# A change to a kernel

A Trainium2 kernel in raw Bass. Each change is traced through the code before it is run; then its result is given, and at the end why.

## The inputs

The reference program's inputs, by name, type and shape:

~~~text
x: float32 [2048, 64]
adj: int32 [2048, 2048]
L0_gnn_W: float32 [64, 64]
L0_gnn_a: float32 [128, 1]
L1_gnn_W: float32 [64, 64]
L1_gnn_a: float32 [128, 1]
L2_gnn_W: float32 [2, 64, 64]
L2_gnn_lin_w: float32 [2, 128, 32]
L2_gnn_lin_b: float32 [2, 32]
L2_gnn_attn: float32 [2, 32, 1]
L2_gnn_mlp_w: float32 [192, 64]
L2_gnn_mlp_b: float32 [64]
L3_gnn_w_k: float32 [64, 8]
L3_gnn_w_q: float32 [64, 8]
~~~

## The kernel

This version passes the check below. Parts that the changes do not touch are left out, as marked.

~~~python
import math
from contextlib import ExitStack
import concourse.bass as bass
from concourse import mybir
P = 128
N = 2048
F = 64
NB = N // P
CH = 1024
NCH = N // CH
CB = CH // P
HB = CB // 2
BANK = 512
U = 4
GAT = 4
# ... lines 16 to 24 left out
FIX = GAT
# ... lines 26 to 31 left out
CONST = {}
_at = 0
for _name, _width in (("ident", P), ("center", P), ("half", 2), ("lwT", 2 * P), ("atv", 2), ("lbv", 2),
                      ("av", GAT * 2), ("pick", 2), ("wt", GAT * 2 * (F + 2)), ("win", WIN), ("wTt", GAT * P)):
# ... lines 36 to 39 left out
LATE = {"mw": (0, 3 * P), "wkq": (3 * P, 4 * EMB), "mb": (3 * P + 4 * EMB, 1),
        "restore": (3 * P + 4 * EMB + 1, P)}
LATE_WIDTH = 4 * P + 4 * EMB + 1
def program(nc, xT_d, cst_d, late_d, adjT_d, out_d):
# ... lines 44 to 47 left out
    with ctx:
# ... lines 49 to 52 left out
        def sem(name):
            return ctx.enter_context(nc.semaphore(name))
# ... lines 55 to 67 left out
        def const(name):
            if name in LATE:
                at, width = LATE[name]
                return late[:, at:at + width]
            at, width = CONST[name]
            return cst[:, at:at + width]
        ident, center, pick = const("ident"), const("center"), const("pick")
        wt = const("wt").rearrange("p (l k) -> p l k", l=GAT)
        wt4 = const("wt").rearrange("p (l h f) -> p l h f", l=GAT, h=2)
        half = const("half")
# ... lines 78 to 80 left out
        wTt = const("wTt")[0:F].rearrange("p (l k) -> p l k", l=GAT)
        av = const("av")[0:F].rearrange("p (l t) -> p l t", l=GAT)
# ... lines 83 to 95 left out
        hq = sb("hq", [P, NCH, BANK])
# ... lines 97 to 107 left out
        sq = sb("sq", [P, NCH, BANK])
# ... lines 109 to 125 left out
        nvs = sb("nvs", [P, GAT])
        nvb = sb("nvb", [P, GAT])
# ... lines 128 to 131 left out
        ff = sb("ff", [P, NB])
# ... lines 133 to 143 left out
        sT = sq[:, 1, :]
        seed = sb("seed", [P, 2])
        cg = h0
        Y = [t[:] for t in Wh]
        recB = [hq[:, c, :] for c in range(NCH)]
        z = [sS[:], sq[:, 0, :]]
        X = [ps(f"X{k}", [P, CH]) for k in range(2)]
        PROD = [ps(f"PROD{k}", [P, BANK]) for k in range(2)]
        S = ps("S", [P, BANK])
        M = ps("M", [P, BANK])
        EA = [M, S]
        EB = PROD
# ... lines 156 to 172 left out
        d_psum = sem("d_psum")
        sq_ready = sem("sq_ready")
        g_ready = sem("g_ready")
        h_ready = sem("h_ready")
        var_psum = sem("var_psum")
# ... lines 178 to 215 left out
        rec_psum = sem("rec_psum")
        om_ready = sem("om_ready")
        t_ready = sem("t_ready")
        rp_ready = sem("rp_ready")
        e_ready = sem("e_ready")
        mlp_psum = sem("mlp_psum")
        c2_psum = sem("c2_psum")
        cg_ready = sem("cg_ready")
        sq2_ready = sem("sq2_ready")
# ... lines 225 to 230 stand in the diff
        top_scores = sem("top_scores")
        top_read = sem("top_read")
        part_scores = sem("part_scores")
        part_read = sem("part_read")
        m3_ready = sem("m3_ready")
        mrow_psum = sem("mrow_psum")
        mrow_ready = sem("mrow_ready")
        s_ready = sem("s_ready")
        a_masked = sem("a_masked")
# ... lines 240 to 252 left out
        PART = [M, S, PROD[1]]
# ... lines 254 to 260 left out
        def back(n):
            return PROD[0][:] if n == 0 else (X[0][:, BANK:CH], M[:])[n % 2]
# ... lines 263 to 277 left out
        def blocks(c, hh):
            return slice(CB * c + HB * hh, CB * c + HB * (hh + 1))
        def bank(c, hh):
            return (EA, EB)[hh][c]
        def shift_bank(l, q):
            if l == 0 and q >= 2:
                return (PROD[1], M)[q - 2][:]
            return X[q // 2][:, (q % 2) * BANK:(q % 2 + 1) * BANK]
        def row_bank(n, hh):
            if n < NCH:
                return bank(n % 2, hh)
            return (X[1][:, 0:BANK] if n % 2 == 0 else M, EB[n % 2])[hh]
        def slot(n):
            return stage[:, SLOT_OF[n], :] if SLOT_OF[n] < 8 else aB[:, CH:N].bitcast(i32)
        def uses(n):
            return sum(1 for m in range(n + 1) if SLOT_OF[m] == SLOT_OF[n])
        def by_dve(n):
            return n < NB and n % 3 == 0
        def copies_by_dve(n):
            return sum(1 for m in range(n + 1) if by_dve(m))
        def copies_by_act(n):
            return sum(1 for m in range(n + 1) if not by_dve(m))
        def centred(n):
            return EA[n % 2] if n >= 6 else EB[n % 2]
        def sums_of(n):
            return EB[n % 2] if n >= 6 else EA[n % 2]
        def feat(hh):
            return slice(F * hh, F * (hh + 1))
        def cols(c):
            return slice(c * CH, (c + 1) * CH)
        def half_cols(c, hh):
            return slice(c * CH + hh * BANK, c * CH + (hh + 1) * BANK)
        @block.sync
        def _(sp):
            sp.dma_start(cst[:, 0:FIRST], cst_d[:, 0:FIRST]).then_inc(ld_c, 16)
            sp.dma_start(x[:], xT_d.rearrange("c p n -> p c n")).then_inc(ld_x, 16)
# ... lines 314 to 329 left out
        def _(pool):
# ... lines 331 to 341 left out
            def inverse_root(dst, src):
                n_root[0] += 1
                pool.wait_ge(var_ready, n_root[0])
                pool.tensor_tensor(dst, src, mhalf[:], ALU.pow).then_inc(r_ready, 1)
            def below_one(c):
                pool.tensor_scalar(xq[:, c, :], x[:, c, :], -1.0, None, ALU.add).then_inc(xq_ready, 1)
            def mix_terms(c):
                pool.wait_ge(h0_ready, c + 1)
                pool.tensor_scalar(xq[:, c, :], h0[:, c, :], SLOPE, -(1 - SLOPE), ALU.mult, ALU.add).then_inc(xq_ready, 1)
# ... lines 351 to 358 left out
            for lf in (1, 2):
                for c in range(NCH):
                    inverse_root(part_of(rr, c), part_of(var, c))
                    if lf == 1:
                        pool.wait_ge(x_new, c + 1)
                        below_one(c)
            for c in range(NCH):
                mix_terms(c)
            pool.wait_ge(reachsq_ready, 1)
# ... lines 368 to 373 stand in the diff
            act.wait_ge(consts, N_C)
            act.activation(seed[:, 0:1], lnS[:], ACT.Square)
            def square(n):
                act.wait_ge(d_psum, n + 1)
                act.activation(sq[:, n % 2, :], centred(n)[:], ACT.Square).then_inc(sq_ready, 1)
            def w_row(n):
                act.wait_ge(wrow_psum, n + 1)
                act.activation(row3[:], EB[n % 2][:].bitcast(bf16)[0:PARTS, :], ACT.Copy).then_inc(wrow_ready, 1)
            def w_broadcast(n):
                c = n % 2
                act.wait_ge(wB_psum, n + 1)
                for hh in range(2):
                    act.activation(wB[:, half_cols(c, hh)], row_bank(n, hh)[:], ACT.Copy).then_inc(wB_ready, 1)
            def shift_rows(l, lo, hi):
                act.wait_ge(nv_param, 1 + l // 3)
                for q in range(lo, hi):
                    act.wait_ge(nv_psum, 4 * l + q + 1)
                    act.activation(aB[:, q * BANK:(q + 1) * BANK], shift_bank(l, q),
                                   ACT.Identity, bias=nvb[:, l:l + 1], scale=nvs[:, l:l + 1]).then_inc(nv_ready, 1)
# ... lines 393 to 402 left out
            def sum_copy(l, c):
                act.wait_ge(p_free, (NCH * l + c + 1) * NB // 2)
                act.activation(sS[:], S[:], ACT.Copy).then_inc(s_copied, 1)
                act.wait_ge(prod_done, NCH * l + c + 1)
                act.activation(pS, PROD[c][:], ACT.Copy).then_inc(p_copied, 1)
            def elu_exp(l, c):
# ... lines 409 to 416 left out
                if l < 2:
                    ins = act.activation(eo, om, ACT.Exp)
                else:
                    ins = act.activation(eo, om, ACT.Exp, bias=lnS[:, 0:1])
                ins.then_inc(e_ready, 1)
            def feature_squares():
                act.wait_ge(h0_ready, NCH)
                act.activation(g[:].rearrange("p c n -> p (c n)"), Wh[0][:].rearrange("p b f -> p (b f)"),
                               ACT.Square).then_inc(wsquare_ready, 1)
            def centred_copy(c):
                act.wait_ge(c2_psum, c + 1)
                act.activation(cg[:, c, :], EA[c][:], ACT.Copy).then_inc(cg_ready, 1)
                act.activation(sq[:, c, :], EA[c][:], ACT.Square).then_inc(sq2_ready, 1)
            def kq_rows(c):
                act.wait_ge(kT_psum, c + 1)
# ... lines 432 to 437 stand in the diff
                b, part = n % NB, cols(n // NB)
                act.wait_ge(adj_ready, n + 1)
                act.activation(adj[:, b, part], nadj[:, b, part], ACT.Identity, bias=1.0,
                               saturate=False).then_inc(adj8_act, 1)
            adjacency8(1)
            adjacency8(2)
            w_row(0)
            w_broadcast(0)
# ... lines 446 to 452 left out
            for l in range(GAT):
# ... lines 454 to 473 left out
                for k in range(NB):
# ... lines 475 to 481 left out
                    if k == 11 and l == 3:
                        square(2 * GAT - 2)
# ... lines 484 to 493 left out
            def max_rows(c):
                act.wait_ge(mrow_psum, c + 1)
                act.activation(KQ[KPAD:KROWS, c, 0, :], PROD[1][:].bitcast(bf16)[KPAD:KROWS, :], ACT.Copy).then_inc(mrow_ready, 1)
# ... lines 497 to 499 left out
            def totals_copy(c):
# ... lines 501 to 503 left out
                act.activation(sT, PROD[c][:], ACT.Copy).then_inc(rowsum_ready, 1)
            def reciprocal_copy(c):
                act.wait_ge(rowrec_psum, c + 1)
                act.activation(recB[c], (M, X[0])[c][:, 0:BANK], ACT.Copy).then_inc(recB_ready, 1)
            def turned(n):
                act.wait_ge(zT_psum, n + 1)
                q, c = n // NCH, n % NCH
                new = Y[q % 2][:, CB * c:CB * (c + 1), :].rearrange("p (h b) f -> p b h f", h=2)
                act.activation(new, back(n).rearrange("p (b h f) -> p b h f", b=HB, h=2),
                               ACT.Copy).then_inc(y_ready, 1)
# ... lines 514 to 520 stand in the diff
                if k == LOW_AT + 2:
                    max_rows(1)
            for k in range(NB):
                attention(NB + k)
                if k == 2:
                    totals_copy(0)
                if k == 8:
                    reciprocal_copy(0)
                if k == 14:
# ... lines 530 to 535 left out
        def _(pe):
            pe.wait_ge(consts, N_C)
            pe.wait_ge(ld_c, 16)
            for l in range(2):
# ... lines 540 to 542 left out
                last = pe.matmul(X[0][:, 8 + l:9 + l], lbv[:, l:l + 1].broadcast_to([32, P]), atv[:, l:l + 1],
                                 start=True, stop=True)
            last.then_inc(pe_prep, 1)
            def repeat(bank_of, count):
                for _ in range(count):
                    pe.matmul(bank_of[:, 0:BANK], bigI[:], nadj[:, 0, 0:BANK], start=True, stop=True)
            def centre(n):
                out = EB[n % 2][:]
                if n < 2:
                    pe.matmul(out, center, x[:, n, :], start=True, stop=True).then_inc(d_psum, 1)
                elif n % 2 == 0:
                    pe.wait_ge(p_copied, n - 1)
                    pe.wait_ge(x_new, n - 1)
                    pe.matmul(out, center, x[:, 0, :], start=True, stop=True).then_inc(d_psum, 1)
                else:
                    pe.wait_ge(rp_ready, n - 1)
                    pe.matmul(out, center, rp, start=False, stop=False)
                    pe.wait_ge(e_ready, n - 1)
                    pe.matmul(out, center, eo, start=False, stop=True).then_inc(d_psum, 1)
            def centre_old(n):
                pe.wait_ge(p_copied, n - 1)
                pe.wait_ge(xq_ready, n - 1)
                pe.matmul(EB[n % 2][:], center, xq[:, n % 2, :], start=True, stop=False)
            def column_sums(out, c, at):
                for bb in range(HB):
                    last = pe.matmul(out[:, at + 2 * bb:at + 2 * bb + 2], sq[:, c, bb * P:(bb + 1) * P], half,
                                     start=True, stop=True)
                return last
            def variances(n):
                pe.wait_ge(sq_ready, n + 1)
                column_sums(sums_of(n), n % 2, 300).then_inc(var_psum, 1)
            def features(n):
                lf, c = n // 2, n % 2
                src = g if lf < 3 else h1
                if lf < 3:
                    pe.wait_ge(g_ready, n + 1)
                    pe.wait_ge(var_ready, n + 1)
                else:
                    pe.wait_ge(h_ready, c + 1)
                width = 2 * (F + 2)
                for bb in range(HB):
                    last = pe.matmul(bank(c, bb // 2)[:, (bb % 2) * width:(bb % 2 + 1) * width],
                                     src[:, c, bb * P:(bb + 1) * P], wt[:, lf, :], start=True, stop=True)
                last.then_inc(wh_psum, 1)
            def w_rows(n):
                c = n % 2
                pe.wait_ge(w3_ready, n + 1)
                for b in range(CB):
                    last = pe.transpose(EB[c][:].bitcast(bf16)[0:PARTS, b * P:(b + 1) * P], w3[:, CB * c + b, :], identb[:])
# ... lines 592 to 598 left out
            def root_broadcast(c):
                pe.wait_ge(wB_ready, 2 * (4 + c + 1))
                for b in range(CB):
                    hh, bb = b // HB, b % HB
                    col = rr[:, CB * c + b:CB * c + b + 1].broadcast_to([P, F])
                    last = pe.matmul(EB[c][feat(hh), bb * P:(bb + 1) * P], col, ident, start=True, stop=True)
                last.then_inc(rb_psum, 1)
            def reach_row():
                pe.wait_ge(vext_ready, 1)
                pe.wait_ge(p_copied, 5)
                pe.transpose(PROD[0][0:2, 0:P], vext[:], ident).then_inc(vrow_psum, 1)
            def reach_spread():
                pe.wait_ge(diag_ready, 1)
                pe.matmul(PROD[0][:, 0:2], onef2[:], diag2[:], start=True, stop=True).then_inc(range_psum, 1)
            def early_levels(l, lo, hi):
                pe.wait_ge(level_ready, 2 * l)
                pe.wait_ge(wh_ready, 2 * (2 * l + 1))
                for jb in range(lo, hi):
                    for q in range(4):
                        pe.matmul(M[WIN * q:WIN * (q + 1), :], level[:, jb, :],
                                  adj[:, jb, q * BANK:(q + 1) * BANK], start=jb == 0, stop=False)
            def top_levels(l):
                pe.wait_ge(level_ready, 2 * l + 1)
                pe.wait_ge(wB_ready, 2 * (2 * l + 1))
                for jb in range(CB if l else 0, NB):
                    if l == 0:
                        chunk_levels(0, jb)
                        continue
                    for q in range(4):
                        last = pe.matmul(M[WIN * q:WIN * (q + 1), :], level[:, jb, :],
                                         adj[:, jb, q * BANK:(q + 1) * BANK], start=jb == 0, stop=jb == NB - 1)
# ... lines 630 to 633 left out
                elif l:
                    repeat(X[0], 4)
                else:
                    for hh in range(2):
                        repeat(X[1][:, hh * BANK:(hh + 1) * BANK], 1)
                shift_products(l, 0, 4 if l else 2)
            def chunk_levels(c, jb):
                if by_dve(NB * c + jb):
                    pe.wait_ge(adj8_dve, copies_by_dve(NB * c + jb))
                else:
                    pe.wait_ge(adj8_act, copies_by_act(NB * c + jb))
                for q in range(2 * c, 2 * c + 2):
                    last = pe.matmul(M[WIN * q:WIN * (q + 1), :], level[:, jb, :],
                                     adj[:, jb, q * BANK:(q + 1) * BANK], start=jb == 0, stop=jb == NB - 1)
                if jb == NB - 1:
                    last.then_inc(top_psum, 1)
            def shift_products(l, lo, hi):
# ... lines 651 to 653 left out
                for q in range(lo, hi):
                    rows = slice(WIN * q, WIN * (q + 1))
# ... lines 656 to 664 left out
            def products(l, c, k):
                t = NB * (NCH * l + c) + k
                pe.wait_ge(p_ready, t + 1)
                for hh in range(2):
                    last = pe.matmul(PROD[c][feat(hh), :], Wh[l % 2][:, k, :], prob[:, t % U, hh * BANK:(hh + 1) * BANK],
# ... lines 670 to 674 left out
            def sums(l, c, k):
# ... lines 676 to 683 left out
                for strip in range(4):
                    tile, hh = t - 1 + strip // 2, strip % 2
                    src = acc[c] if tile == t - 1 and k - 1 in added(c_all) else prob[:, tile % U, :]
                    last = pe.matmul(S[32 * strip:32 * strip + 32, :], onesf[:, 0:32],
                                     src[:, hh * BANK:(hh + 1) * BANK], start=k == first_sum(c_all),
                                     stop=k == NB - 1)
                last.then_inc(p_free, 1)
            def total(l, c):
                pe.wait_ge(s_copied, NCH * l + c + 1)
                for bb in range(HB):
                    last = pe.matmul(EA[c][:, 2 * bb:2 * bb + 2], sS[:, bb * P:(bb + 1) * P], pick, start=True, stop=True)
                last.then_inc(sum_psum, 1)
            def reciprocal_rows(l, c):
                pe.wait_ge(rec_ready, NCH * l + c + 1)
                for bb in range(HB):
                    for hh in range(2):
                        col = rec8[:, 2 * bb + hh:2 * bb + hh + 1].broadcast_to([P, F])
                        last = pe.matmul(EA[c][feat(hh), bb * P:(bb + 1) * P], col, ident, start=True, stop=True)
                last.then_inc(rec_psum, 1)
            def mlp(c):
                n = NCH * 3 + c
                pe.wait_ge(ld_late, 16)
                pe.wait_ge(p_copied, n + 1)
                for k, src in enumerate((h0, h1)):
                    pe.matmul(EB[c][:], mw[:, k, :], src[:, c, :], start=k == 0, stop=False)
                pe.wait_ge(t_ready, n + 1)
                pe.matmul(EB[c][:], mw[:, 2, :], tb, start=False, stop=False)
                pe.wait_ge(e_ready, n + 1)
                pe.matmul(EB[c][:], mw[:, 2, :], eo, start=False, stop=True).then_inc(mlp_psum, 1)
            def centre_mlp(c):
                pe.wait_ge(x_new, 2 * 2 + c + 1)
                pe.matmul(EA[c][:], center, x[:, c, :], start=True, stop=True).then_inc(d_psum, 1)
            def centre_again(c):
                pe.wait_ge(g_ready, 6 + c + 1)
                pe.matmul(EA[c][:], center, g[:, c, :], start=True, stop=True).then_inc(c2_psum, 1)
            def keys(c):
                pe.wait_ge(var_ready, 7 + 2 * c)
                pe.wait_ge(cg_ready, c + 1)
                pe.wait_ge(sq2_ready, c + 1)
                column_sums(EB[c], c, 0)
                for bb in range(HB):
                    last = pe.matmul(EB[c][:, 16 + bb * 4 * EMB:16 + (bb + 1) * 4 * EMB],
                                     cg[:, c, bb * P:(bb + 1) * P], wkq, start=True, stop=True)
                last.then_inc(kq_psum, 1)
            def first_turn(c):
                for bb in range(HB):
                    last = pe.transpose(M[:, bb * P:(bb + 1) * P], cg[:, c, bb * P:(bb + 1) * P], ident)
                last.then_inc(y0_psum, 1)
            def key_rows(c):
                pe.wait_ge(kst_ready, c + 1)
                for t, st in ((1, Qst), (0, Kst)):
                    for b in range(CB):
# ... lines 736 to 743 left out
            for l in range(GAT):
# ... lines 745 to 750 left out
            pe.matmul(X[1][:, 0:FIX], onesf[0:F, 0:1].broadcast_to([F, P]), wsq[:], start=True,
# ... lines 752 to 757 left out
            for l in range(GAT):
# ... lines 759 to 761 left out
                repeat(M, 17 if l else 8)
# ... lines 763 to 768 left out
                for c in range(NCH):
                    for p in range(NB // 2):
# ... lines 771 to 780 left out
                        if l == 0 and c == 0:
# ... lines 782 to 789 left out
                            for jb in range(4 + k if p else 2, 6 + k if p < 6 else 0):
                                chunk_levels(1, jb)
# ... lines 792 to 826 left out
                        else:
# ... lines 828 to 831 left out
                            if p == 5:
                                variances(6)
                                centre_again(0)
                            if p == 6:
                                keys(0)
                if l == 3:
                    repeat(X[0], 2)
# ... lines 839 to 841 left out
                if l < 2:
# ... lines 843 to 850 left out
                    repeat(X[0], 2)
                if l == 2:
# ... lines 853 to 856 left out
                    repeat(X[0], 4)
            def key_block(c, t, b, side=slice(0, P)):
                return slice(0, KPAD), c, t, slice(b * P + side.start, b * P + side.stop)
            def top_score(s):
                cs, b = s // CB, s % CB
                if s >= 2:
                    pe.wait_ge(top_read, s - 1)
                for hh in range(2):
                    last = pe.matmul(X[s % 2][:, hh * BANK:(hh + 1) * BANK], KQ[key_block(0, 0, b)],
                                     KQ[0:KPAD, cs, 1, hh * BANK:(hh + 1) * BANK], start=True, stop=True)
                last.then_inc(top_scores, 1)
            def part_score(h):
                b, q = h // 4, h % 4
                if h >= 3:
                    pe.wait_ge(part_read, h - 2)
                for side in range(2):
                    last = pe.matmul(PART[h % 3][feat(side), :], KQ[key_block(1, 0, b, feat(side))],
                                     KQ[0:KPAD, q // 2, 1, (q % 2) * BANK:(q % 2 + 1) * BANK], start=True, stop=True)
                last.then_inc(part_scores, 1)
            def max_rows(c):
                pe.wait_ge(m3_ready, c + 1)
# ... lines 878 to 896 stand in the diff
                                         KQ[0:KROWS, jb // CB, 1, (jb % CB) * P + F * side:(jb % CB) * P + F * (side + 1)],
                                         KQ[0:KROWS, c, 0, hh * BANK:(hh + 1) * BANK], start=not by_product(s), stop=True,
                                         skip_group_check=True)
                last.then_inc(s_ready, 1)
            def propagate(out, c, src, jb):
                for hh in range(2):
                    last = pe.matmul(out[feat(hh), :], src[:, jb, :], kept(c, jb)[:, hh * BANK:(hh + 1) * BANK],
                                     start=jb == 0, stop=jb == NB - 1)
                return last
            def absorb(s):
# ... lines 907 to 909 left out
                last = propagate(PROD[s // NB], s // NB, Y[1], s % NB)
                if s % NB == NB - 1:
                    last.then_inc(q_psum, 1)
            def row_totals(c):
                pe.wait_ge(rowsum_ready, c + 1)
                for bb in range(HB):
                    last = pe.matmul((M, X[0])[c][:, 2 * bb:2 * bb + 2], sT[:, bb * P:(bb + 1) * P],
                                     ident[:, F - 1::F], start=True, stop=True)
                last.then_inc(rowsum_psum, 1)
            def spread_totals(c):
                pe.wait_ge(rowrec_ready, c + 1)
                for b in range(CB):
                    hh, bb = b % 2, b // 2
                    col = rec8[:, b:b + 1].broadcast_to([P, F])
                    last = pe.matmul((M, X[0])[c][feat(hh), bb * P:(bb + 1) * P], col, ident, start=True, stop=True)
                last.then_inc(rowrec_psum, 1)
            def turn(n):
# ... lines 927 to 929 left out
                for bb in range(HB):
                    rows = z[n % 2][:, bb * P:(bb + 1) * P]
                    if n < NCH:
                        last = pe.matmul(back(n)[:, bb * P:(bb + 1) * P], rows, restore, start=True, stop=True)
                    else:
                        last = pe.transpose(back(n)[:, bb * P:(bb + 1) * P], rows, ident)
                last.then_inc(zT_psum, 1)
                if n < NCH:
                    if n:
                        pe.wait_ge(x_restored, n)
                    pe.matmul(S[:], restore, z[n], start=True, stop=True).then_inc(restored_psum, 1)
            key_rows(0)
            mlp(1)
            pe.wait_ge(kT_ready, 2)
# ... lines 944 to 969 stand in the diff
                if s + 2 < 2 * NB:
                    score(s + 2)
                for h in range(EARLY + A_ROUND * s, min(EARLY + A_ROUND * (s + 1), 4 * CB)):
                    part_score(h)
                if s == LOW_AT + 1:
                    max_rows(1)
                if s:
                    absorb(s - 1)
# ... lines 978 to 984 left out
            for q in range(1, 4):
                for c in range(NCH):
                    n = NCH * q + c
                    for jb in range(NB):
                        if c == 0 and jb == 0:
# ... lines 990 to 992 left out
                        if c == 0 and jb == CB:
                            pe.wait_ge(y_ready, n)
                        if c == 1 and jb == 0:
                            pe.wait_ge(z_ready, n - 2)
                        last = propagate(PROD[c] if q % 2 == 0 else X[1][:, c * BANK:(c + 1) * BANK], c, Y[(q + 1) % 2], jb)
                        if q == 1 and c == 0:
                            if jb == 1:
                                row_totals(1)
                            if jb == 3:
                                spread_totals(1)
                        if jb == (6 if q == 1 else 3) and n - 1 < 3 * NCH and (c == 0):
                            turn(n - 1)
                        if jb == 4 and c == 1 and q < 3:
# ... lines 1006 to 1008 left out
        def _(dve):
            steps = [0]
            def link(ins):
                steps[0] += 1
                ins.then_inc(dve_step, 1)
                dve.wait_ge(dve_step, steps[0])
            def signal(ins, s, value):
                ins.then_inc(s, 1)
                dve.wait_ge(s, value)
            def bcast(t, n):
                return t.unsqueeze(2).broadcast_to([P, t.shape[1], n])
            def split(src, dst):
                link(dve.tensor_copy(dst[0], src))
                link(dve.tensor_tensor(r1[:], src, dst[0], ALU.subtract))
                link(dve.tensor_copy(dst[1], r1[:]))
# ... lines 1024 to 1030 stand in the diff
                dve.wait_ge(var_psum, n + 1)
                dve.tensor_scalar(var[:, CB * c:CB * (c + 1)].rearrange("p (h b) -> p h b", h=2),
                                  sums_of(n)[:, 300:300 + CB].rearrange("p (b h) -> p h b", h=2), 1.0 / F, 1e-5,
                                  ALU.mult, ALU.add).then_inc(var_ready, 1)
            def quarter(t, c, i):
                return t[:, CB * c:CB * (c + 1)].rearrange("p (h i b) -> p h i b", h=2, i=2)[:, :, i, :]
            def feature_block(n, i):
                return bank(n % 2, i)[:, 0:4 * (F + 2)].rearrange("p (b h f) -> p h b f", b=2, h=2)
            def features(n):
# ... lines 1040 to 1044 left out
                for i in range(2):
                    raw = feature_block(n, i)[:, :, :, F:F + 2]
                    if lf < 3:
                        scale = quarter(rr, c, i).unsqueeze(3).broadcast_to([P, 2, 2, 2])
                        link(dve.tensor_tensor(dst[:, :, i, :, :], raw, scale, ALU.mult))
                    else:
                        link(dve.tensor_copy(dst[:, :, i, :, :], raw))
            def feature_rows(n, i):
# ... lines 1053 to 1055 left out
                if lf < 3:
                    scale = quarter(rr, c, i).unsqueeze(3).broadcast_to([P, 2, 2, F])
                    ins = dve.tensor_tensor(dst, raw, scale, ALU.mult)
                else:
                    ins = dve.tensor_copy(dst, raw)
                ins.then_inc(wh_ready, 1)
            def row_parts(n):
                lf, c = n // 2, n % 2
                u = uv[lf % 2][:, CB * c:CB * (c + 1), 0]
                if lf < 2:
                    link(dve.tensor_scalar(wS[:], u, -(1 - SLOPE), None, ALU.mult))
                else:
                    link(dve.tensor_scalar(wS[:], u, cb[:, lf - 2:lf - 1], -(1 - SLOPE), ALU.add, ALU.mult))
                signal(split(wS[:], [w3[:, CB * c:CB * (c + 1), k] for k in range(PARTS)]), w3_ready, n + 1)
            def value_levels(l):
# ... lines 1071 to 1073 left out
                dve.tensor_scalar(v8[par][:], v, 1 - SLOPE, None, ALU.mult)
                dve.tensor_scalar(v2[par][:], v, SLOPE, None, ALU.mult)
            def block_levels(l, lo, hi):
                v = uv[l % 2][:, lo:hi, 1]
                link(dve.scalar_tensor_tensor(gridz[:, lo:hi, :], v.unsqueeze(2).broadcast_to([P, hi - lo, WIN]),
                                              istep[:, l:l + 1], win.unsqueeze(1).broadcast_to([P, hi - lo, WIN]),
                                              ALU.mult, ALU.add))
# ... lines 1081 to 1087 left out
            def reach_diagonal():
                dve.wait_ge(vrow_psum, 1)
                link(dve.tensor_reduce(rowx[:], PROD[0][0:2, 0:P], AX.X, ALU.max))
                dve.tensor_scalar(diag2[:], ident[0:2, 0:2], rowx[:], None, ALU.mult).then_inc(diag_ready, 1)
            def reach_square():
                dve.wait_ge(range_psum, 1)
                dve.tensor_scalar(rng[:, 0:1], PROD[0][:, 0:1], 1e-30, None, ALU.max).then_inc(reachsq_ready, 1)
            def reach_bound():
                dve.wait_ge(reach_ready, 1)
                link(dve.tensor_tensor(reach[:], reach[:], rng[:, 0:1], ALU.mult))
                link(dve.tensor_scalar(reach[:], reach[:], (1 - SLOPE) * 1.001 / REACH, SLOPE, ALU.mult, ALU.add))
                link(dve.tensor_scalar(bound[:, 3:4], bound[:, 3:4], reach[:], None, ALU.mult))
                link(dve.tensor_scalar(step[:, 3:4], bound[:, 3:4], 2.0 / SPAN, None, ALU.mult))
                link(dve.reciprocal(istep[:, 3:4], step[:, 3:4]))
                dve.tensor_scalar(nvs[:, 3:4], step[:, 3:4], -1.0, None, ALU.mult)
                signal(dve.scalar_tensor_tensor(nvb[:, 3:4], step[:, 3:4], float(LOW * WIN + LEAN), bound[:, 3:4],
                                                ALU.mult, ALU.add), nv_param, 2)
            def weight_squares():
                dve.wait_ge(prep_ready, 3)
                dst = wt4[0:F, 0:FIX, 0, F + 1:F + 2].rearrange("p l t -> p (l t)")
                dve.tensor_tensor(wsq[:], dst, dst, ALU.mult).then_inc(wsq_ready, 1)
# ... lines 1109 to 1111 left out
            def value_bounds():
                dve.wait_ge(norm_ready, 1)
                link(dve.tensor_tensor(bound[:], norm[:], normsq[:], ALU.mult))
                link(dve.tensor_scalar(bound[:], bound[:], REACH, None, ALU.mult))
                link(dve.tensor_scalar(step[:], bound[:], 2.0 / SPAN, None, ALU.mult))
                link(dve.reciprocal(istep[:], step[:]))
                dve.tensor_scalar(nvs[:, 0:FIX], step[:], -1.0, None, ALU.mult)
                signal(dve.scalar_tensor_tensor(nvb[:, 0:FIX], step[:], float(LOW * WIN + LEAN), bound[:], ALU.mult,
                                                ALU.add), nv_param, 1)
            def top_codes(n, rows):
                dve.wait_ge(top_psum, n)
                dve.tensor_scalar(code[rows, :], M[rows, :].bitcast(i32), float(LOW * 2 ** 16), float(TOP * 2 ** 16), ALU.max,
                                  ALU.min).then_inc(code_ready, 1)
            def low_rows(l, c, hh):
                return sq[:, hh, :] if l == 0 and c == 0 else tbuf[:, hh * BANK:(hh + 1) * BANK]
            def target_first(l, c, hh):
# ... lines 1128 to 1130 left out
                link(dve.scalar_tensor_tensor(low_rows(l, c, hh), aB[:, b], SLOPE, wB[:, b], ALU.mult, ALU.subtract))
# ... lines 1132 to 1142 left out
            def accumulate(l, c, k):
# ... lines 1144 to 1146 left out
                if k == 1:
                    ins = dve.tensor_tensor(acc[c], prob[:, (t - 1) % U, :], prob[:, t % U, :], ALU.add)
                else:
                    dve.wait_ge(p_added, added_by(c_all, k) - 1)
                    ins = dve.tensor_tensor(acc[c], acc[c], prob[:, t % U, :], ALU.add)
                ins.then_inc(p_added, 1)
            def reciprocals(l, c):
                n = NCH * l + c
                dve.wait_ge(sum_psum, n + 1)
                dve.reciprocal(rec8[:], EA[c][:, 0:CB]).then_inc(rec_ready, 1)
            def falling(l, c):
# ... lines 1158 to 1160 left out
                dve.scalar_tensor_tensor(om, pS, 0.0, EA[c][:], ALU.min, ALU.mult).then_inc(om_ready, 1)
            def rising(l, c):
                dve.wait_ge(rec_psum, NCH * l + c + 1)
                dve.wait_ge(p_copied, NCH * l + c + 1)
                signal(dve.scalar_tensor_tensor(rp, pS, 0.0, EA[c][:], ALU.max, ALU.mult), rp_ready, NCH * l + c + 1)
            def shifted(l, c):
# ... lines 1167 to 1169 left out
                signal(dve.scalar_tensor_tensor(tb, rp, s, xq[:, c, :], ALU.mult, ALU.add), t_ready, n + 1)
            def activated(l, c):
                n = NCH * l + c
                dve.wait_ge(e_ready, n + 1)
                ins = dve.tensor_tensor((x, x, h1)[l][:, c, :], tb, eo, ALU.add)
                if l < 2:
                    signal(ins, x_new, n + 1)
                else:
                    signal(ins, h_ready, n - 3)
            def input_rows(c):
                dve.wait_ge(rb_psum, c + 1)
                signal(dve.tensor_tensor(h0[:, c, :], g[:, c, :], EB[c][:], ALU.mult), h0_ready, c + 1)
            def mlp_rows(c):
                dve.wait_ge(ld_late, 16)
                dve.wait_ge(mlp_psum, c + 1)
                ins = dve.scalar_tensor_tensor(x[:, c, :], EB[c][:], mb, x[:, c, :], ALU.add, ALU.add)
                signal(ins, x_new, 2 * 2 + c + 1)
            def norms(c):
                dve.wait_ge(kq_psum, c + 1)
                dve.wait_ge(r_ready, 7 + 2 * c)
                b = slice(CB * c, CB * (c + 1))
                link(dve.tensor_tensor(var[:, b].rearrange("p (h b) -> p h b", h=2),
                                       EB[c][:, 0:CB].rearrange("p (b h) -> p h b", h=2),
                                       rr[:, b].rearrange("p (h b) -> p h b", h=2), ALU.mult))
                link(dve.tensor_tensor(var[:, b], var[:, b], rr[:, b], ALU.mult))
                dve.tensor_scalar(var[:, b], var[:, b], 1e-24, None, ALU.max).then_inc(var_ready, 1)
            def keys_scaled(c):
                dve.wait_ge(r_ready, 8 + 2 * c)
                b = slice(CB * c, CB * (c + 1))
                link(dve.tensor_tensor(ff[:, b], ff[:, b], rr[:, b], ALU.mult))
                link(dve.tensor_scalar(ffk[:, b], ff[:, b], 1.0 / math.sqrt(EMB), None, ALU.mult))
                raw = EB[c][:, 16:16 + HB * 4 * EMB].rearrange("p (b h e) -> p h b e", b=HB, h=2)
                new = kq[:].rearrange("p (h b) t e -> p h b t e", h=2)
                def spread(t):
                    return t[:, b].rearrange("p (h b) -> p h b", h=2).unsqueeze(3).broadcast_to([P, 2, HB, EMB])
                dve.tensor_tensor(new[:, :, :, 0, :], raw[:, :, :, 0:EMB], spread(ffk), ALU.mult)
                link(dve.tensor_tensor(new[:, :, :, 1, :], raw[:, :, :, EMB:], spread(ff), ALU.mult))
            def keys_split(c):
                dve.wait_ge(keys_clear, 3)
                link(dve.tensor_copy(parts[:, :, :, 0, :], kq[:]))
                link(dve.tensor_tensor(kqr[:], kq[:], parts[:, :, :, 0, :], ALU.subtract))
                link(dve.tensor_copy(parts[:, :, :, 1, :], kqr[:]))
                link(dve.tensor_tensor(kqr[:], kqr[:], parts[:, :, :, 1, :], ALU.subtract))
                link(dve.tensor_copy(parts[:, :, :, 2, :], kqr[:]))
                if c:
                    dve.wait_ge(kT_psum, c)
                Ks = Kst[:, :, 0:KR].rearrange("p n (a r) -> p n a r", a=PARTS)
                Qs = Qst[:, :, 0:KR].rearrange("p n (a b e) -> p n a b e", a=PARTS, b=PARTS)
                for t in range(PARTS):
# ... lines 1219 to 1232 stand in the diff
            dve.tensor_scalar(bigI[:], ident, BIG, None, ALU.mult).then_inc(dve_const, 1)
            dve.wait_ge(pe_prep, 1)
            dve.tensor_copy(cb[:], X[0][:, 8:10])
            dve.tensor_copy(av[:, 2:4, :], X[0][0:F, 0:4].rearrange("p (l t) -> p l t", l=2)).then_inc(prep_ready, 1)
            def mask_words(n):
                dve.wait_ge(ld_adj[SLOT_OF[n]], 16 * uses(n))
                dve.tensor_scalar(nadj[:, n % NB, cols(n // NB)], slot(n), 0, -1.0, ALU.is_gt, ALU.add).then_inc(adj_ready, 1)
            def convert(n):
                dve.wait_ge(ld_adj[SLOT_OF[n]], 16 * uses(n))
# ... lines 1242 to 1254 left out
            for hh in range(2):
                dve.tensor_copy(wt4[feat(hh), :, hh, F:F + 2],
                                X[0][feat(hh), 16:16 + 2 * GAT].rearrange("p (l t) -> p l t", l=GAT)).then_inc(prep_ready, 1)
# ... lines 1258 to 1270 left out
            for l in range(GAT):
# ... lines 1272 to 1283 left out
                top_codes(l + 2 if l else 1, slice(0, P if l else P // 2))
# ... lines 1285 to 1296 left out
                for k in range(NB):
                    exponents(l, 0, k)
                    if l == 0:
# ... lines 1300 to 1302 left out
                        if k == 13:
                            top_codes(2, slice(P // 2, P))
# ... lines 1305 to 1376 left out
            def top_maxima(s):
                cs, b = s // CB, s % CB
                dve.wait_ge(top_scores, s + 1)
                dve.tensor_reduce(tops[:, b, cs:cs + 1], X[s % 2][:], AX.X, ALU.max).then_inc(top_read, 1)
# ... lines 1381 to 1392 left out
            def masked(s):
                dve.wait_ge(a_ready, s + 1)
                dve.scalar_tensor_tensor(kept(0, s), nadj[:, s, cols(0)], 1.0, kept(0, s), ALU.add,
                                         ALU.mult).then_inc(a_masked, 1)
            def row_reciprocals(c):
# ... lines 1398 to 1400 left out
                dve.reciprocal(rec8[:], (M, X[0])[c][:, 0:CB]).then_inc(rowrec_ready, 1)
            def scaled(n):
# ... lines 1403 to 1409 left out
                src = PROD[c][:] if q % 2 == 0 else X[1][:, c * BANK:(c + 1) * BANK]
                ins = dve.tensor_tensor(z[n % 2], src, recB[c], ALU.mult)
                signal(ins, z_ready, n + 1)
                if q % 2:
                    coef = (0.5, 1.0 / 6.0)[q // 2]
                    ins = dve.scalar_tensor_tensor(x[:, c, :], z[n % 2], coef, x[:, c, :], ALU.mult, ALU.add)
                    if q == 3:
                        ins.then_inc(out_ready, 1)
                    else:
                        link(ins)
            def restored(c):
                dve.wait_ge(restored_psum, c + 1)
                signal(dve.tensor_tensor(x[:, c, :], x[:, c, :], S[:], ALU.add), x_restored, c + 1)
# ... lines 1423 to 1439 stand in the diff
            for h in range(4 * CB):
                part_maxima(h)
            max_parts(1)
            for s in range(NB):
                if not by_product(s):
                    masked(s)
            row_reciprocals(0)
            scaled(0)
# ... lines 1448 to 1453 left out
def kernel(**inputs):
# ... lines 1455 to 1461 left out
    def put(name, value, rows=slice(None)):
        to, table = (late, LATE) if name in LATE else (cst, CONST)
        at, width = table[name]
        to[rows, at:at + width] = value
    put("ident", np.eye(P))
    put("center", np.kron(np.eye(2), np.eye(F) - 1.0 / F))
# ... lines 1468 to 1471 left out
    for hh in range(2):
        rows = slice(F * hh, F * (hh + 1))
        wide = np.zeros((F, GAT, 2, F + 2), dtype=np.float32)
        wide[:, :, hh, 0:F] = w.transpose(1, 0, 2)
        put("wt", wide.reshape(F, -1), rows)
        both = np.zeros((F, 3, 2, F), dtype=np.float32)
# ... lines 1478 to 1482 left out
        put("half", np.arange(2) == hh, rows)
        put("mb", a["L2_gnn_mlp_b"].reshape(F, 1), rows)
    restore = np.eye(P)
    for hh in range(2):
# ... lines 1487 to 1491 left out
    put("wTt", np.concatenate([wT, wT], axis=2).reshape(F, -1), slice(0, F))
    av = np.zeros((F, GAT, 2), dtype=np.float32)
    for l, name in enumerate(("L0_gnn_a", "L1_gnn_a")):
        av[:, l, :] = a[name].reshape(2, F).T
    put("av", av.reshape(F, -1), slice(0, F))
    put("lwT", a["L2_gnn_lin_w"].transpose(2, 0, 1).reshape(32, -1), slice(0, 32))
    put("atv", a["L2_gnn_attn"][:, :, 0].T, slice(0, 32))
    put("lbv", a["L2_gnn_lin_b"].T, slice(0, 32))
# ... lines 1500 to 1514 left out
~~~

## The check

Each version is built for the chip and then run in the instruction-level simulator with its race detector on. The run must end, and the outputs must be finite and agree with the reference within bounds. A version can fail by a data race, a semaphore race, a deadlock, NaN or inf, wrong values, a read of memory that it has not written, or a refusal by the build. The simulator fills memory that was never written with NaN and refuses most reads of bytes that still belong to an earlier tile.

## Change 1, to the kernel above

~~~diff
--- before.py
+++ after.py
@@ -225,6 +225,7 @@
         kq_psum = sem("kq_psum")
         y0_psum = sem("y0_psum")
         y0_ready = sem("y0_ready")
+        y0_ones = sem("y0_ones")
         kst_ready = sem("kst_ready")
         kT_psum = sem("kT_psum")
         kT_ready = sem("kT_ready")
@@ -368,6 +369,9 @@
             pool.tensor_tensor(reach[:], rng[:, 0:1], mhalf[:, 0:1], ALU.pow).then_inc(reach_ready, 1)
             for c in range(NCH):
                 inverse_root(part_of(rr, c), part_of(var, c))
+                if c:
+                    pool.wait_ge(y0_psum, 1)
+                    pool.memset(Y[1][:, :, F - 1:F], 1.0).then_inc(y0_ones, 1)
                 inverse_root(part_of(ff, c), part_of(var, c))
         @block.scalar
         def _(act):
@@ -432,6 +436,15 @@
                 for t in (1, 0):
                     act.activation(KQ[0:KROWS, c, t, :], bank(c, t)[:].bitcast(bf16)[0:KROWS, :],
                                    ACT.Copy).then_inc(kT_ready, 1)
+            def first_rows(c):
+                act.wait_ge(kst_ready, c + 1)
+                act.wait_ge(y0_psum, c + 1)
+                for bb in range(HB):
+                    for hh in range(2):
+                        b = CB * c + HB * hh + bb
+                        ins = act.activation(Y[1][:, b, 0:F - 1], M[:, (2 * bb + hh) * F:(2 * bb + hh) * F + F - 1],
+                                             ACT.Identity, scale=ff[:, b:b + 1])
+                ins.then_inc(y0_ready, 1)
             for n in range(NCH):
                 square(n)
             def adjacency8(n):
@@ -514,7 +527,9 @@
             kq_rows(0)
             square(2 * GAT - 1)
             centred_copy(1)
+            first_rows(0)
             kq_rows(1)
+            first_rows(1)
             max_rows(0)
             for k in range(NB):
                 attention(k)
@@ -878,19 +893,23 @@
                 for b in range(CB):
                     last = pe.transpose(PROD[1][:].bitcast(bf16)[KPAD:KROWS, b * P:(b + 1) * P], w3[:, CB * c + b, :], identb[:])
                 last.then_inc(mrow_psum, 1)
-            def score(s):
+            def score_masks(s):
                 c, jb = s // NB, s % NB
-                if s % NB == 0:
-                    pe.wait_ge(mrow_ready, c + 1)
-                if s == 0:
+                if s < 2:
                     pe.wait_ge(top_read, NB)
-                if s >= 2:
+                else:
                     pe.wait_ge(a_ready, s - 1)
                 if by_product(s):
                     for hh in range(2):
                         for side in range(2):
                             pe.matmul(X[s % 2][feat(side), hh * BANK:(hh + 1) * BANK], bigI[:, feat(side)],
                                       nadj[:, jb, half_cols(c, hh)], start=True, stop=False, skip_group_check=True)
+            def score(s):
+                c, jb = s // NB, s % NB
+                if s > 1:
+                    score_masks(s)
+                if jb == 0:
+                    pe.wait_ge(mrow_ready, c + 1)
                 for hh in range(2):
                     for side in range(2):
                         last = pe.matmul(X[s % 2][feat(side), hh * BANK:(hh + 1) * BANK],
@@ -944,26 +963,38 @@
             top_score(0)
             centre_mlp(1)
             top_score(1)
+            pe.wait_ge(sq_ready, 2 * GAT)
+            centre_again(1)
             variances(7)
             top_score(2)
-            centre_again(1)
             first_turn(0)
             top_score(3)
             keys(1)
-            for b in range(4, 7):
-                top_score(b)
+            top_score(4)
+            repeat(PROD[0], 2)
+            top_score(5)
+            repeat(PROD[0], 3)
+            top_score(6)
+            repeat(PROD[0], 4)
+            top_score(7)
+            repeat(PROD[0], 3)
             key_rows(1)
-            top_score(7)
-            pe.wait_ge(y0_ready, 2)
+            pe.wait_ge(y0_ones, 1)
+            pe.wait_ge(y0_ready, 1)
             first_turn(1)
+            repeat(PROD[0], 3)
             pe.wait_ge(kT_ready, 3)
             for b in range(CB, NB):
                 top_score(b)
+                repeat(PROD[0], 2)
             pe.wait_ge(kT_ready, 4)
-            pe.wait_ge(y0_ready, 4)
+            pe.wait_ge(y0_ready, 2)
             part_score(0)
             part_score(1)
+            score_masks(0)
             max_rows(0)
+            score_masks(1)
+            repeat(PROD[0], 2)
             score(0)
             score(1)
             for s in range(2 * NB):
@@ -1024,7 +1055,10 @@
                 link(dve.tensor_tensor(r2[:], r1[:], dst[1], ALU.subtract))
                 return dve.tensor_copy(dst[2], r2[:])
             def clip(n):
-                dve.wait_ge(sq_ready, n + 1)
+                if n == 2 * GAT - 1:
+                    dve.wait_ge(d_psum, n + 1)
+                else:
+                    dve.wait_ge(sq_ready, n + 1)
                 signal(dve.tensor_scalar(g[:, n % 2, :], centred(n)[:], 0.0, None, ALU.max), g_ready, n + 1)
             def variance(n):
                 c = n % 2
@@ -1219,14 +1253,6 @@
                     dve.tensor_copy(Ks[:, :, t, :], parts[:, :, 0, :, :].rearrange("p n a e -> p n (a e)"))
                     ins = dve.tensor_copy(Qs[:, :, :, t, :], parts[:, :, 1, :, :])
                 signal(ins, kst_ready, c + 1)
-            def first_rows(c):
-                dve.wait_ge(y0_psum, c + 1)
-                b = slice(CB * c, CB * (c + 1))
-                new = Y[1][:, b, 0:F - 1].rearrange("p (h b) f -> p b h f", h=2)
-                old = M[:].rearrange("p (b h f) -> p b h f", b=HB, h=2)[:, :, :, 0:F - 1]
-                scale = ff[:, b].rearrange("p (h b) -> p b h", h=2).unsqueeze(3).broadcast_to([P, HB, 2, F - 1])
-                dve.memset(Y[1][:, b, F - 1:F], 1.0).then_inc(y0_ready, 1)
-                dve.tensor_tensor(new, old, scale, ALU.mult).then_inc(y0_ready, 1)
             dve.wait_ge(consts, N_C)
             dve.wait_ge(ld_c, 16)
             dve.tensor_copy(identb[:], ident).then_inc(dve_const, 1)
@@ -1423,17 +1449,17 @@
             mlp_rows(1)
             top_maxima(0)
             clip(7)
+            top_maxima(1)
             variance(7)
-            for b in range(1, 4):
+            for b in range(2, 4):
                 top_maxima(b)
             norms(1)
-            first_rows(0)
-            top_maxima(4)
+            for b in range(4, 6):
+                top_maxima(b)
             keys_scaled(1)
             keys_split(1)
-            for b in range(5, CB):
+            for b in range(6, CB):
                 top_maxima(b)
-            first_rows(1)
             for b in range(CB, NB):
                 top_maxima(b)
             max_parts(0)
~~~

### Trace

1. The hunks in order.
- A semaphore `y0_ones` is added.
- Pool gains `memset(Y[1][:, :, F - 1:F], 1.0)` in the final root loop, at c = 1, after `y0_psum` reaches 1.
- ACT gains `first_rows(c)`: it reads M and `ff`, writes `Y[1]` and increments `y0_ready` once per chunk.
- The ACT calls become `centred_copy(1)`, `first_rows(0)`, `kq_rows(1)`, `first_rows(1)`.
- `score` is split so that `score_masks` can run early on X[0] and X[1].
- The PE tail is reordered: `centre_again(1)` now precedes `variances(7)`, `repeat(PROD[0], ..)` fillers are added, and the `y0_ready` thresholds become 1 and 2.
- `clip(7)` waits on `d_psum` rather than `sq_ready`.
- `first_rows` is removed from DVE.
- DVE's tail reorders the `top_maxima` calls.

2. Who writes and reads the `ones` column? `Y[1]` is `Wh[1]`, last read by PE in the layer 3 products. `first_turn(0)` follows `mlp(1)` in PE order, and `mlp(1)` waits `p_copied` 8. So `y0_psum` 1 means those reads are over. PE takes `pe.wait_ge(y0_ones, 1)` before any `absorb`. ACT writes columns 0..62 and Pool writes column 63, so they share no bytes.

3. Is the index map of the new ACT `first_rows` the same? With c=0, bb=0, hh=1: b = 4, and the M columns start at F. With c=1, bb=3, hh=1: b = 8+4+3 = 15, and the columns start at 7·64 = 448. The removed view read `(b h f)` into `(h b)`, which is the same map. The scale `ff[:, b:b + 1]` is a [P,1] operand. It is final after `keys_scaled(c)`, and `act.wait_ge(kst_ready, c + 1)` covers that. ACT may read PSUM and write SBUF, so the instruction is legal.

4. M across the two turns. `first_turn(0)` overwrites M after `kT_ready` 2 (ACT has read key rows 0) and after `keys(0)` waited `sq2_ready` 1. `first_turn(1)` waits `y0_ready` 1, which the last ACT read of chunk 0 signals; the Trainium skill calls the ACT queue strict FIFO. `part_score(0)` into M waits `y0_ready` 2. Each threshold matches one increment per chunk.

5. Do the fillers damage PROD[0]? EB[0] last held key rows 0, read by `kq_rows(0)`, and `pe.wait_ge(kT_ready, 2)` precedes the first filler. Later use is `propagate` with `start=jb == 0`. PART does not include PROD[0]. No damage there.

6. Early masks: can they overwrite unread scores? `score_masks(0)` and `score_masks(1)` wait `top_read` 16, so X[0] and X[1] are both drained. Between mask and score, PE writes PROD[1] and PROD[0] only, which are other banks, so the written-bits set in X survive. For s = 16 the order is `a_ready` 15, the masks, then `mrow_ready` 2. This holds.

7. Is there a cycle? `top_score(7)` needs `top_read` 6. DVE reaches `top_maxima(5)` after `norms(1)`, which needs `keys(1)`, issued after `top_score(3)`. Pool's memset wait needs `first_turn(0)`, which precedes `keys(1)` and needs nothing from Pool's later ff root. ACT's `first_rows(0)` needs `kst_ready` 1 and `y0_psum` 1, both before `key_rows(1)`. `kq_rows(1)` needs `key_rows(1)`, which needs `keys_split(1)`, after `top_maxima(5)`. No cycle appears.

8. `clip(7)` and `square(7)`. Both now start on `d_psum` 8, and both read `centred(7)` = EA[1] = S, one on DVE and one on ACT. Nothing orders the two reads. The Trainium skill's PSUM page says that a ScalarE read with a VectorE read on one bank and quadrant also raises a collision. Whether the check counts two reads is not shown. As an overwrite hazard S is covered: `pe.wait_ge(sq_ready, 2 * GAT)` and `centre_again`'s `g_ready` 8 both precede the next write of S. The collision stays open as a second candidate.

9. What did the old order of `variances(7)` and `centre_again(1)` protect? `variances(7)` runs `column_sums(sums_of(7), 1, 300)`, whose stationary operand is `sq[:, c, bb * P:(bb + 1) * P]` with c = 1. So PE reads `sq[:, 1, :]`, written by `square(7)`.
ACT's next call is `centred_copy(1)`: `act.wait_ge(c2_psum, c + 1)`, then the copy into `cg[:, 1, :]`, then `act.activation(sq[:, c, :], EA[c][:], ACT.Square)`, which writes the same `sq[:, 1, :]`.
Before the change PE issued `variances(7)`, `top_score(2)`, `centre_again(1)`. `c2_psum` 2 came from a later matmul, and matmuls complete in program order, so the reads of `sq[:, 1, :]` were over when ACT wrote.

10. The new order by hand. PE waits `sq_ready` 8, runs `centre_again(1)` and raises `c2_psum` to 2. Only then does it issue `variances(7)`, whose wait `sq_ready` 8 is already met: four matmuls reading `sq[:, 1, 0:512]`. ACT is released by the same `c2_psum` 2, performs one copy and then overwrites `sq[:, 1, :]`.
Does another wait hold ACT? `centred_copy` is printed whole, and `c2_psum` is its only wait. `var_psum` is waited on by DVE, and no printed ACT line between `square(7)` and `centred_copy(1)` takes it. Is it `cg_ready` or `sq2_ready`? ACT raises those and does not wait on them. So the PE read and the ACT write of the same SBUF bytes are unordered.

11. Would the values go wrong as well? The ACT copy of 512 columns takes several hundred nanoseconds first, and four tiny matmuls probably finish before the Square. The numbers are therefore likely right, and the fault is one of ordering. In the earlier chunk, `variances(6)` still precedes `centre_again(0)`, so only chunk 1 is exposed.

12. Weighing. Masks, fillers, the `ones` column and the moved `first_rows` are ordered by the lines quoted. The unordered pair on `sq[:, 1, :]` exists on every schedule, because no semaphore leads from `variances(7)` to ACT's Square. The ACT and DVE reads of S are a further possible conflict of the same class. The forecast is that the race detector reports a data race.

Verdict before the run: it fails with a data race (chance of passing: 4 in 100).

### Result

The version failed with a data race.

~~~text
PsumBankConflict: PSUM bank conflict (core 0): Activation READ(S) and the earlier DVE READ(S) both use PSUM bank 6, partitions 0-31, and nothing orders them: the earlier instruction is DVE instruction #436 and engine Activation is only synchronized with DVE instructions through #434.
Prior Instruction I-4831 : DVE TensorScalarPtr wait:S[d_psum]>=8 out=[dt.float32@g_set+512:[[1024, 128], [1, 512]]] in=[dt.float32@S_set:[[512, 128], [1, 512]], 0] op0=AluOpType.max reverse0=False op1=AluOpType.bypass reverse1=False apply_transpose=False is_tensor_scalar_addr=False is_scalar_tensor_tensor=False is_tensor_tensor_scan=False negate_second_output=False  update:S[g_ready]++1
Current Instruction I-808 : ACT Activation wait:S[d_psum]>=8 out=[dt.float32@sq_set+512:[[1024, 128], [1, 512]]] in=[dt.float32@S_set:[[512, 128], [1, 512]], 0, 1, 0] func=ActivationFunctionType.Square  update:S[sq_ready]++1
~~~

## Trying a fix

Step 8 found this: ACT I-808, `square(7)`, and DVE I-4831, `clip(7)` (#436), both wait `d_psum` 8 and read S, bank 6; ACT is synchronized only through #434. One read must follow the other. Steps 9 and 10's `sq[:, 1, :]` hazard needs mending too.

~~~diff
--- before.py
+++ after.py
@@ -380,4 +380,6 @@
             def square(n):
                 act.wait_ge(d_psum, n + 1)
+                if n == 2 * GAT - 1:
+                    act.wait_ge(g_ready, n + 1)
                 act.activation(sq[:, n % 2, :], centred(n)[:], ACT.Square).then_inc(sq_ready, 1)
             def w_row(n):
@@ -965,6 +967,6 @@
             top_score(1)
             pe.wait_ge(sq_ready, 2 * GAT)
+            variances(7)
             centre_again(1)
-            variances(7)
             top_score(2)
             first_turn(0)
~~~

`g_ready` 8 puts ACT's read of S after `clip(7)`, whose early start stays. `variances(7)` now precedes the matmul raising `c2_psum` to 2, so its reads end before ACT's second Square. No cycle appears: `clip(7)` needs `centre_mlp(1)` and `top_score(0)`, neither of which needs `square(7)`. No counts change. The rest of the reordered tail, partly left out, may still hide a fault, but its printed waits hold. Chance of passing: 85 in 100.

The patched version passed the check.

The pass confirms that the reported conflict is gone. The added wait cures it and keeps `clip(7)`'s early start; it gives up `square(7)`'s start alongside `clip(7)`. The swap takes back one line order of the change to mend the pair on `sq[:, 1, :]`. No run tested either hunk alone, so the pass does not show that the swap was needed; the patched version was not run on a chip.

## Why change 1 failed

Two engines may not touch one PSUM bank and quadrant unordered, even for two reads: so says the Trainium skill's PSUM page, and the check holds to it. Before the change, DVE's wait on `sq_ready` put `clip(7)` after the ACT read; the change dropped that order for n = 7 only.

A chip would be harmed if the reads overlap, which nothing prevents since both wait on the same semaphore value: the page reports `PSUM_COLLISION` and mostly wrong data for a ScalarE read against a VectorE read.

The trace in hindsight. The forecast was right, but it rested mainly on another pair. Step 8 reached the reported one and left it open; steps 9 and 10 decided the forecast through `sq[:, 1, :]`.

Step 6 is inexact in "PROD[1] and PROD[0] only": where `by_product(1)` holds, which left-out lines decide, `score_masks(1)` writes X[1] between `score_masks(0)` and `score(0)`; and `score(0)` writes X[0] between `score_masks(1)` and `score(1)`. Neither write touches the other tile's banks, so its conclusion holds.

The result settles step 8's doubt: the check counts two reads.

The `sq` pair is a second fault by the printed code, which no message reported. The patched version removes it by issuing `variances(7)` before `centre_again(1)`. Step 11 is a guess about timing, and passes over the collision.

To carry over. When a wait that ordered two engines is loosened or moved, check whether something still orders their accesses to each PSUM bank and quadrant that both use: two reads need an order there as well.
